# A change to a kernel

A Trainium2 kernel in raw Bass. Each change is traced through the code before it is run; then its result is given, and at the end why.

## The inputs

From the reference program:

~~~python
kernel_name = 'mk_recurrent_d2_jaxref_r8_7d2e1e'
~~~

The reference program's inputs, by name, type and shape:

~~~text
L0_attn_Z: float32 [8, 512, 128]
L0_attn_in_proj_w: float32 [512, 128]
L0_attn_conv_w: float32 [256, 4]
L0_attn_conv_b: float32 [256]
L0_attn_x_proj_w: float32 [40, 256]
L0_attn_dt_proj_w: float32 [256, 8]
L0_attn_dt_proj_b: float32 [256]
L0_attn_A_log: float32 [256, 16]
L0_attn_D: float32 [256]
L0_attn_out_proj_w: float32 [128, 256]
L0_attn_mlp_w1: float32 [512, 128]
L0_attn_mlp_b1: float32 [512]
L0_attn_mlp_w2: float32 [128, 512]
L0_attn_mlp_b2: float32 [128]
L0_attn_norm1_w: float32 [128]
L0_ffn_Wg: float32 [128, 24]
L0_ffn_W1: float32 [24, 128, 512]
L0_ffn_b1: float32 [24, 512]
L0_ffn_W2: float32 [24, 512, 128]
L0_ffn_b2: float32 [24, 128]
L0_ffn_ln_hid_w: float32 [4, 512]
L0_ffn_ln_hid_b: float32 [4, 512]
L0_ffn_ln_out_w: float32 [128]
L0_ffn_ln_out_b: float32 [128]
L1_attn_gamma: float32 [128]
L1_attn_w_qkv: float32 [3072, 128]
L1_attn_w_out: float32 [128, 1024]
L1_ffn_wg: float32 [128, 128]
L1_ffn_we: float32 [128, 128, 128]
~~~

## The kernel

This version passes the check below. Parts that the changes do not touch are left out, as marked.

~~~python
from contextlib import ExitStack
import numpy as np
import concourse.bass as bass
from concourse import mybir
F32 = mybir.dt.float32
BF16 = mybir.dt.bfloat16
U32 = mybir.dt.uint32
ALU = mybir.AluOpType
ACT = mybir.ActivationFunctionType
AX_X = mybir.AxisListType.X
P = 128
B, L, D = 8, 512, 128
N_TOK = B * L
NT = N_TOK // P
TB = L // P
DI, DS, DTR, KC = 256, 16, 8, 4
HALF = DI // P
DFF = 512
FC = DFF // P
# ... lines 20 to 25 stand in the diff
        self.eng, self.sem, self.n = eng, sem, 0
    def __call__(self, ins):
        self.n += 1
# ... lines 29 to 31 left out
class Scope:
    def __init__(self, nc, ctx, tag):
        self.nc, self.ctx, self.tag = nc, ctx, tag
    def sb(self, name, shape, dt=F32):
        return self.ctx.enter_context(self.nc.sbuf_tensor(f"{self.tag}_{name}", shape, dt))
    def ps(self, name, shape, dt=F32):
        return self.ctx.enter_context(self.nc.psum_tensor(f"{self.tag}_{name}", shape, dt))
    def sem(self, name):
        return self.ctx.enter_context(self.nc.semaphore(f"{self.tag}_{name}"))
class Arena:
    def __init__(self, buf):
        self.buf, self.used = buf, 0
    def sb(self, name, shape, dt=F32):
        per_row = int(np.prod(shape[1:]))
        words = -(-per_row * mybir.dt.size(dt) // 4)
        part = self.buf[0:shape[0], self.used:self.used + words]
        self.used += words
        assert self.used <= self.buf.shape[1], name
        if dt is not F32:
            part = part.bitcast(dt)[:, 0:per_row]
        dims = "abcd"[:len(shape) - 1]
        return part.rearrange(f"p ({' '.join(dims)}) -> p {' '.join(dims)}", **dict(zip(dims, shape[1:])))
def bcast(ap, n):
    return ap.unsqueeze(2).broadcast_to([ap.shape[0], ap.shape[1], n])
class FirstBatch:
    def __init__(self, nc, ctx, w, xT, spare, scratch):
        self.nc, self.w, self.xT = nc, w, xT
        s = Scope(nc, ctx, "sc")
        self.bc3 = s.sb("bc3", [96, 2, L], BF16)
        self.dt = s.sb("dt", [P, 2, 2, L])
        self.u = s.sb("u", [P, 2, 2, L])
        self.negA = spare.sb("negA", [P, 2, DS])
        self.diagD = spare.sb("diagD", [P, HALF, P])
        self.logs = scratch.sb("logs", [P, HALF, 2, L])
        self.lost = scratch.sb("lost", [P, HALF, L])
        self.dtr = scratch.sb("dtr", [DTR, L])
        self.rest = self.logs[0:96, 0, 0, :]
        self.mid = self.logs[0:96, 0, 1, :].bitcast(BF16)[:, 0:L]
        self.chain = s.sem("first_chain")
        self.a_chain = s.sem("first_a_chain")
        self.exp_A = s.sem("exp_A")
        self.neg_A = s.sem("neg_A")
        self.diag_D = s.sem("diag_D")
        self.xp_ready = s.sem("xp_ready")
        self.dr_copied = s.sem("dr_copied")
        self.hi_copied = s.sem("hi_copied")
        self.mid_copied = s.sem("mid_copied")
        self.sum_ready = s.sem("sum_ready")
        self.bc_read = s.sem("bc_read")
        self.bc_done = s.sem("bc_done")
        self.dt_product = s.sem("dt_product")
        self.mag_read = s.sem("mag_read")
        self.ln_ready = s.sem("ln_ready")
        self.dt_done = s.sem("dt_done")
        self.u_ready = s.sem("u_ready")
# ... lines 87 to 100 left out
    def scalar_copies(self, act, p_x):
        act.wait_ge(self.xp_ready, 1)
        self.nc.scalar.activation(self.dtr[:, :], p_x[96:96 + DTR, :], ACT.Copy).then_inc(self.dr_copied, 1)
        self.nc.scalar.activation(self.bc3[:, 0, :], p_x[0:96, :], ACT.Copy).then_inc(self.hi_copied, 1)
    def scalar_mid(self, act):
        act.wait_ge(self.bc_read, 1)
        self.nc.scalar.activation(self.mid, self.rest, ACT.Copy)
        self.nc.scalar.activation(self.bc3[32:64, 0, :], self.rest[32:64, :], ACT.Copy).then_inc(self.mid_copied, 1)
    def scalar_logs(self, act, h, p_x):
        sc, logs, lost, bias = self.nc.scalar, self.logs[:, h], self.lost[:, h], self.w["dt_b"][:, h:h + 1]
# ... lines 111 to 114 left out
        sc.activation(lost[:, :], p_x, ACT.Abs, bias=bias).then_inc(self.mag_read, 1)
        act.wait_ge(self.mag_read, h + 1)
        sc.activation(logs[:, 0, :], lost[:, :], ACT.Exp, scale=-1.0).then_inc(self.a_chain, 1)
        act.wait_ge(self.a_chain, h + 1)
        sc.activation(lost[:, :], logs[:, 0, :], ACT.Identity, bias=1.0).then_inc(self.sum_ready, 1)
        sc.activation(logs[:, 1, :], logs[:, 0, :], ACT.Ln, bias=1.0).then_inc(self.ln_ready, 1)
# ... lines 121 to 125 left out
            ins = v.tensor_scalar(self.diagD[:, h, :], self.w["ident"], self.w["D"][:, h:h + 1], None, ALU.mult)
# ... lines 127 to 134 left out
    def vector_softplus(self, dve, h):
# ... lines 136 to 141 left out
        v.tensor_tensor(lost[:, :], logs[:, 1, :], lost[:, :], ALU.subtract).then_inc(self.chain, 1)
        dve.wait_ge(self.chain, 2 * h + 2)
        v.tensor_tensor(self.dt[:, 0, h, :], self.dt[:, 0, h, :], lost[:, :], ALU.add).then_inc(self.dt_done, 1)
# ... lines 145 to 151 stand in the diff
        mv = s.sb("mv", [P, NT, 2])
        nm = s.sb("nm", [P, NT])
        rstd = s.sb("rstd", [P, NT])
# ... lines 155 to 161 left out
        var_ready = s.sem("var_ready")
        root_ready = s.sem("root_ready")
        scale_ready = s.sem("scale_ready")
        normed = s.sem("normed")
        turned = s.sem("turned")
        evacuated = s.sem("evacuated")
# ... lines 168 to 173 stand in the diff
        activated_late = s.sem("activated_late")
        block = ctx.enter_context(nc.Block())
        def tiles(b):
            return slice(b * TB, (b + 1) * TB)
# ... lines 178 to 186 left out
        def _(sp):
            def load_x(h):
                sp.dma_start(x_rows[:, h * 8:(h + 1) * 8, :],
# ... lines 190 to 195 left out
                sp.dma_start(dst, src).then_inc(early_in, 16)
            for dst, src in late:
# ... lines 198 to 212 stand in the diff
                        out=xg[:, e, h, :], out_offset=None, in_=xn_dram.rearrange("p t d -> (p t) d"),
                        in_offset=bass.IndirectOffsetOnAxis(ap=r.tab[:, h, e:e + 1], axis=0),
                    ).then_inc(gathered1[e], 16)
        @block.vector
        def _(dve):
# ... lines 218 to 220 left out
            for g in range(B + 1):
                if g < B:
# ... lines 223 to 230 left out
                    v.tensor_scalar(rstd[:, tiles(g)], mv[:, tiles(g), 1], 1e-5, None, ALU.add).then_inc(var_ready, 1)
# ... lines 232 to 301 left out
        def scalar_steps(act):
# ... lines 303 to 308 left out
            for k, n in enumerate(order):
                b, e = divmod(n, 4)
                if on_vector(n):
                    act.wait_ge(product, k + 1)
                    nc.scalar.activation(xT[:, e, b * L:(b + 1) * L], pj[:, k % 3, :], ACT.Copy,
                                         scale=w["conv_cols"][:, e, KC - 1:KC]).then_inc(tapped, 1)
                    waiting.append(n)
                else:
                    act.wait_ge(product, k + 1)
                    if e < HALF:
                        nc.scalar.activation(xT[:, e, b * L:(b + 1) * L], pj[:, k % 3, :], ACT.Silu,
                                             bias=w["conv_b"][:, e:e + 1]).then_inc(activated, 1)
# ... lines 321 to 383 left out
PE_SLOTS, ACT_SLOTS, DVE_SLOTS = 4, 2, 2
# ... lines 385 to 710 left out
        eps = kept.eps
# ... lines 712 to 733 left out
        def tiles(b):
            return slice(b * TB, (b + 1) * TB)
# ... lines 736 to 751 left out
                    ins = nc.tensor.transpose(p_t[:, j * P:(j + 1) * P], z[:, b * TB + j, :], w["ident"])
# ... lines 753 to 899 left out
    def __init__(self, part, eps):
        kept = Arena(part)
        self.eps = eps
        self.acc = kept.sb("acc", [P, NT])
        self.root = kept.sb("root", [P, NT])
        self.rstd = kept.sb("rstd", [P, NT])
        self.nm = kept.sb("nm", [P, NT])
        self.norm1 = kept.sb("norm1", [P, D])
        self.ln_w = kept.sb("ln_w", [P, D])
        self.ln_b = kept.sb("ln_b", [P, D])
# ... lines 910 to 916 left out
class Routing0:
    CHUNK = 16
    GAPS = (3, 1, 4, 4)
    def __init__(self, nc, ctx, w, r, xnT, p_n, spare, over_rows):
        self.nc, self.w, self.r, self.xnT, self.p_n = nc, w, r, xnT, p_n
        s = Scope(nc, ctx, "r0")
        self.NCH = NT // self.CHUNK
        self.steps = NT // HG
        width = HG * E0
        self.lg = s.sb("lg", [P, NT, E0])
        self.ex = s.sb("ex", [P, NT, E0])
        self.mx = s.sb("mx", [P, NT, 8])
        self.ix = s.sb("ix", [P, NT, 8], U32)
        self.idx = s.sb("idx", [P, 2, NT])
        self.m = [s.sb(f"m{k}", [P, NT, E0], BF16) for k in range(2)]
        self.acc = [over_rows.sb(f"acc{k}", [P, self.steps + 1, width], BF16) for k in range(2)]
        self.loc = s.sb("loc", [P, 2, NT])
        self.valid = s.sb("valid", [P, 2, NT])
        self.A = [spare.sb(f"A{k}", [P, NT, CP], BF16) for k in range(2)]
        self.R = [over_rows.sb(f"R{k}", [P, NT, 2, E0], BF16) for k in range(2)]
        self.S = s.sb("S", [P, NT])
        self.d21 = s.sb("d21", [P, NT])
        self.g = s.sb("g", [P, 2, NT])
        self.den = s.sb("den", [P, NT])
        self.rows = s.sb("rows", [P, 2, NT])
        self.tabf = s.sb("tabf", [CP, HG, E0])
        self.p_l = s.ps("p_l", [P, 2, 512])
        self.p_t = s.ps("p_t", [CP, 512])
        self.chain = s.sem("chain")
        self.logits_made = s.sem("logits_made")
        self.logits_used = s.sem("logits_used")
        self.masks = s.sem("masks")
        self.counted = s.sem("counted")
        self.count_used = s.sem("count_used")
        self.shifted = s.sem("shifted")
        self.exps = s.sem("exps")
        self.onehots = s.sem("onehots")
        self.table = s.sem("table")
        self.tab_ready = s.sem("tab_ready")
        self.g_ready = s.sem("g_ready")
        self.g_turned = s.sem("g_turned")
        self.g_copied = s.sem("g_copied")
# ... lines 959 to 965 left out
    def tensor(self, pe):
# ... lines 967 to 970 left out
        for k in range(2):
            if k:
                yield from [None] * self.GAPS[1]
            for c in range(NCH):
# ... lines 975 to 984 left out
                if k:
                    total = acc[0][:, steps:steps + 1, :].broadcast_to([P, steps_c, HG * E0])
# ... lines 987 to 1004 left out
                ins = nc.tensor.transpose(self.p_l[0:E0, b % 2, j * P:(j + 1) * P], self.ex[:, b * TB + j, :], w["ident"])
# ... lines 1006 to 1018 left out
    def vector(self, dve):
        nc, w, r, v = self.nc, self.w, self.r, self.nc.vector
        lg, ex, mx, ix, idx, m, acc = self.lg, self.ex, self.mx, self.ix, self.idx, self.m, self.acc
        loc, valid, A, R, g, den, rows = self.loc, self.valid, self.A, self.R, self.g, self.den, self.rows
        TC, NCH, steps = self.CHUNK, self.NCH, self.steps
        link = Chain(dve, self.chain)
# ... lines 1025 to 1037 left out
        v.tensor_tensor(ex[:, :, :], lg[:, :, :], bcast(mx[:, :, 0], E0), ALU.subtract).then_inc(self.shifted, 1)
# ... lines 1039 to 1065 left out
        link(v.tensor_scalar(valid[:, :, :], loc[:, :, :], float(C0), None, ALU.is_lt))
        for k in range(2):
            link(v.tensor_tensor(A[k][:, :, :], w["iota"][:, 0:CP].unsqueeze(1).broadcast_to([P, NT, CP]),
                                 bcast(loc[:, k, :], CP), ALU.is_equal))
            v.tensor_scalar(R[k][:, :, 0, :], m[k][:, :, :], w["pcol"], None, ALU.mult)
            link(v.tensor_tensor(R[k][:, :, 1, :], m[k][:, :, :], bcast(w["iota"][:, 0:NT], E0), ALU.mult))
            if k == 0:
                yield
# ... lines 1074 to 1080 stand in the diff
                                  w["group_base"][:, 0:HG].unsqueeze(1).broadcast_to([P, steps, HG]), ALU.add)
        link(ins)
        link(v.tensor_copy(r.back[:, :, :], rows[:, :, :]))
        link(v.tensor_tensor(g[:, :, :], g[:, :, :], valid[:, :, :], ALU.mult))
        link(v.tensor_tensor(den[:, :], g[:, 0, :], g[:, 1, :], ALU.add))
        link(v.tensor_scalar(den[:, :], den[:, :], 1e-9, None, ALU.max))
        link(v.reciprocal(den[:, :], den[:, :]))
        for k in range(2):
            link(v.tensor_tensor(r.wk[:, k, :], g[:, k, :], den[:, :], ALU.mult))
# ... lines 1090 to 1092 left out
        link(v.tensor_scalar(self.tabf[:, :, :], pt[:, :, 0, :], float(NT), None, ALU.mult))
        link(v.tensor_tensor(self.tabf[:, :, :], self.tabf[:, :, :], pt[:, :, 1, :], ALU.add))
        link(v.tensor_copy(r.tab[:, :, :], self.tabf[:, :, :]))
        v.tensor_tensor(ex[:, :, :], m[0][:, :, :], bcast(r.wk[:, 0, :], E0), ALU.mult).then_inc(self.tab_ready, 1)
        dve.wait_ge(self.tab_ready, 1)
        link(v.tensor_tensor(lg[:, :, :], m[1][:, :, :], bcast(r.wk[:, 1, :], E0), ALU.mult))
        v.tensor_tensor(ex[:, :, :], ex[:, :, :], lg[:, :, :], ALU.add).then_inc(self.g_ready, 1)
        yield
class Moe0Experts:
    TILES = 2
    UNITS = NT // TILES
    AHEAD = 2
    WORDS = 10752
    def __init__(self, nc, ctx, w, r, arena, xn_dram, W1, y1_dram, r_dram, W2, y2_dram, gathered,
                 w1_in):
        self.nc, self.w, self.r = nc, w, r
        self.xn_rows = xn_dram.rearrange("p t d -> (p t) d")
        self.y1_dram, self.y1_rows = y1_dram, y1_dram.rearrange("h e c n -> (h e c) n")
        self.r_dram, self.r_rows = r_dram, r_dram.rearrange("p t n -> (p t) n")
        self.y2_dram, self.W1, self.W2 = y2_dram, W1, W2
        s = Scope(nc, ctx, "e")
        weights = Arena(arena[:, 0:3 * HID])
# ... lines 1115 to 1121 stand in the diff
        self.hb = middle.sb("hb", [P, 4, HID])
        self.ro = middle.sb("ro", [P, 6, HID])
# ... lines 1124 to 1142 stand in the diff
        self.combined = s.sem("combined")
        self.var_ready = s.sem("var_ready")
        self.scale_ready = s.sem("scale_ready")
# ... lines 1146 to 1153 left out
        self.w1_in = w1_in
        self.gathered1, self.gathered_y, self.gathered2 = gathered[0:4], gathered[4:8], gathered[8:11]
# ... lines 1156 to 1159 left out
    def sync(self, sp):
        for e in range(E0 + 1):
            if e < E0:
                if e >= 3:
                    sp.wait_ge(self.piece_made, 5 * (e - 2))
                    sp.dma_start(self.w1[:, e % 3, :], self.W1[e]).then_inc(self.w1_in[e % 3], 16)
            if e:
                f = e - 1
                sp.wait_ge(self.piece_read, 5 * (f + 1))
                sp.dma_start(self.y1_dram[:, f, :, :].rearrange("h c n -> c h n"),
                             self.out1[:, f % 2, :, :]).then_inc(self.stored1[f % 2], 16)
        sp.wait_ge(self.piece_made, 5 * E0)
        def load_w2(e):
            sp.dma_start(self.w2[:, e % 3, :, :],
                         self.W2[e].rearrange("(f p) d -> p f d", p=P)).then_inc(self.w2_in[e % 3], 16)
        for e in range(3):
            load_w2(e)
        for u in range(self.UNITS):
            t = u * self.TILES
            sp.wait_ge(self.r_ready, u + 1)
            sp.dma_start(self.r_dram[:, t:t + 2, :], self.ro[:, t % 6:t % 6 + 2, :]).then_inc(
                self.stored_r[(t // 2) % 3], 16)
        for e in range(E0):
# ... lines 1183 to 1186 left out
            sp.dma_start(self.y2_dram[:, e, :, :].rearrange("h c n -> c h n"),
# ... lines 1188 to 1190 left out
    def pool(self, pool):
        nc, r = self.nc, self.r
        def gather_x(e):
# ... lines 1194 to 1200 stand in the diff
                    in_offset=bass.IndirectOffsetOnAxis(ap=r.tab[:, h, e:e + 1], axis=0),
                ).then_inc(self.gathered1[e % 4], 16)
        def gather_y(u):
            for t in range(2 * u, min(2 * u + 2, NT)):
                if t >= 4:
                    pool.wait_ge(self.biased, t - 3)
                for k in range(2):
                    nc.gpsimd.indirect_dma_start(
                        out=self.yk[:, t % 4, k, :], out_offset=None, in_=self.y1_rows,
# ... lines 1210 to 1248 left out
        for i in range(3):
            pool.wait_ge(self.stored_r[i], 16 * len(range(i, self.UNITS, 3)))
# ... lines 1251 to 1256 left out
    def tensor(self, pe):
        nc, w, bank = self.nc, self.w, self.bank
        def turn(e):
            k = 5 * e
            if e:
# ... lines 1262 to 1268 stand in the diff
        for e in range(E0):
            for h in range(HG):
                k = 5 * e + 1 + h
                if h == 0:
                    pe.wait_ge(self.piece_read, 5 * e + 1)
                    pe.wait_ge(self.w1_in[e % 3], 16 * (e // 3 + 1))
                elif k >= 2:
                    pe.wait_ge(self.piece_read, k - 1)
                nc.tensor.matmul(bank[0:CP, k % 2, :], self.xgT[:, e % 2, h * CP:(h + 1) * CP],
                                 self.w1[:, e % 3, :], start=True, stop=True).then_inc(self.piece_made, 1)
# ... lines 1279 to 1282 left out
        for u in range(self.UNITS + 4):
            for slot in range(PE_SLOTS):
                t = 2 * u + slot
                if slot < 2 and t < NT:
                    if t < 2:
                        pe.wait_ge(self.piece_read, 5 * E0 - 1 + t)
                    else:
                        pe.wait_ge(self.combined, t - 1)
# ... lines 1291 to 1299 stand in the diff
        yield from [None] * PE_SLOTS
        def product(n):
# ... lines 1302 to 1311 left out
        for n in range(E0 * HG):
# ... lines 1313 to 1317 left out
            else:
                pe.wait_ge(self.combined, NT)
# ... lines 1320 to 1327 left out
    def scalar(self, act):
        nc, bank, ro = self.nc, self.bank, self.ro
        def copy_turned(e):
            act.wait_ge(self.piece_made, 5 * e + 1)
            nc.scalar.activation(self.xgT[:, e % 2, :], bank[:, 5 * e % 2, 0:HG * CP], ACT.Copy).then_inc(
                self.piece_read, 1)
        copy_turned(0)
        for e in range(E0):
            if e >= 2:
                act.wait_ge(self.stored1[e % 2], 16 * (e // 2))
# ... lines 1338 to 1367 stand in the diff
            yield
            act.wait_ge(self.newton, done + 1)
            nc.scalar.activation(square, y, ACT.Square, scale=0.5 ** 0.5).then_inc(self.newton, 1)
            yield
            act.wait_ge(self.newton, done + 2)
            for k in tiles:
                ins = nc.scalar.activation(self.stats[:, k, 0:1], self.stats[:, k, 0:1], ACT.Copy,
                                           scale=self.stats[:, k, 1:2])
# ... lines 1376 to 1378 left out
            nc.scalar.activation(square, square, ACT.Identity, scale=-1.0, bias=self.eps[:, 1:2]).then_inc(self.newton, 1)
            yield
            act.wait_ge(self.newton, done + 4)
            for k in tiles:
                ins = nc.scalar.activation(self.rstd[:, k:k + 1], self.rstd[:, k:k + 1], ACT.Copy,
                                           scale=self.stats[:, k, 0:1])
            ins.then_inc(self.newton, 1)
            yield
            act.wait_ge(self.newton, done + 5)
            for k in tiles:
# ... lines 1389 to 1396 stand in the diff
            if 4 <= u:
                n = u - 4
                act.wait_ge(self.weighted, n + 1)
                rows = ro[:, 2 * n % 6:2 * n % 6 + 2, :]
                nc.scalar.activation(rows, rows, ACT.Relu).then_inc(self.r_ready, 1)
            if 2 <= u < self.UNITS + 2:
# ... lines 1403 to 1406 left out
                for t in range(2 * n, 2 * n + 2):
                    nc.scalar.activation(ro[:, t % 6, :], self.hb[:, t % 4, :], ACT.Identity,
                                         scale=self.rstd[:, t:t + 1], bias=self.nm[:, t:t + 1]).then_inc(
# ... lines 1410 to 1412 left out
            root = iter(refine(n)) if 0 <= n < self.UNITS else iter(())
            next(root, None)
            if u < self.UNITS:
                for t in range(2 * u, 2 * u + 2):
# ... lines 1417 to 1428 stand in the diff
        yield from [None] * ACT_SLOTS
        def copy_out(e):
# ... lines 1431 to 1433 left out
            nc.scalar.activation(self.out2[:, e % 2, :, :].rearrange("p a b -> p (a b)"), bank[0:CP, 1, :],
                                 ACT.Copy).then_inc(self.out2_ready, 1)
        for e in range(E0):
            for h in range(HG):
# ... lines 1438 to 1441 left out
                nc.scalar.activation(self.rT[:, n % 3, :], bank[:, 0, 0:FC * CP], ACT.Copy).then_inc(self.rT_ready, 1)
# ... lines 1443 to 1447 left out
    def vector(self, dve):
        nc, r, v = self.nc, self.r, self.nc.vector
# ... lines 1450 to 1464 stand in the diff
    YK = 16
    def __init__(self, nc, ctx, w, r, y2_dram, xn_dram, xn_rows, s_rows, x_dram, x_rows, weights,
                 gathered, folds, kept, kept_loads, o_rows):
        self.nc, self.w, self.r = nc, w, r
        self.gathered, self.folds, self.kept, self.kept_loads, self.o = gathered, folds, kept, kept_loads, o_rows
        self.before = [16 * HG * E0 // 4] * 4 + [32 * NT // 4] * 4 + [16 * HG * E0 // 3] * 3 + [0] * 5
        self.y2_rows = y2_dram.rearrange("h e c n -> (h e c) n")
        self.xn_rows, self.s_rows, self.x_dram, self.x_rows = xn_rows, s_rows, x_dram, x_rows
        self.xn_dram = xn_dram
        self.out_weight, self.norm_weights, self.weights = weights[0], weights[1:4], weights[4:]
        s = Scope(nc, ctx, "e4")
        self.yk = s.sb("yk", [P, self.YK, 2, D])
        self.stats = s.sb("stats", [P, NT, 6])
        self.mv = s.sb("mv", [P, NT, 2])
        self.rstd, self.nm = kept.rstd, kept.nm
        self.bank = s.ps("bank", [P, 2, TB * D])
        self.chain = s.sem("chain")
        self.d_chain = s.sem("d_chain")
        self.p_chain = s.sem("p_chain")
        self.x_in = s.sem("x_in")
        self.out_in = s.sem("out_in")
        self.norm_in = s.sem("norm_in")
        self.weights_in = s.sem("weights_in")
        self.xn_in = [s.sem(f"xn_in{i}") for i in range(B)]
        self.biased = s.sem("biased")
        self.combined = s.sem("combined")
        self.var_ready = s.sem("var_ready")
        self.root_ready = s.sem("root_ready")
        self.scale_ready = s.sem("scale_ready")
        self.centred = s.sem("centred")
        self.weighted = s.sem("weighted")
        self.kept_in = s.sem("kept_in")
        self.folds_in = s.sem("folds_in")
        self.projected = None
        self.linked = 0
# ... lines 1500 to 1506 stand in the diff
            sp.dma_start(dst, src).then_inc(self.norm_in, 16)
        for b in range(1, 4):
            load_rows(b)
        for dst, src in self.weights:
# ... lines 1511 to 1513 left out
        sp.dma_start(self.x_rows[:, :, :], self.x_dram).then_inc(self.x_in, 16)
# ... lines 1515 to 1522 left out
    def pool(self, pool):
        nc, r, w = self.nc, self.r, self.w
        def gather(t):
            if t >= self.YK:
                pool.wait_ge(self.combined, t - self.YK + 1)
            for k in range(2):
# ... lines 1529 to 1531 left out
                ).then_inc(self.gathered[t % self.YK], 16)
# ... lines 1533 to 1546 left out
    def biases(self, pe, b):
        if b >= 2:
            pe.wait_ge(self.combined, TB * (b - 1))
# ... lines 1550 to 1558 left out
    def centre(self, act, first, end):
        act.wait_ge(self.scale_ready, first // self.HALF_TILES + 1)
        for t in range(first, end):
            self.nc.scalar.activation(self.o[:, t, :], self.o[:, t, :], ACT.Identity, scale=self.rstd[:, t:t + 1],
                                      bias=self.nm[:, t:t + 1]).then_inc(self.centred, 1)
    def link(self, dve, ins):
        self.linked += 1
        ins.then_inc(self.d_chain, 1)
        dve.wait_ge(self.d_chain, self.linked)
# ... lines 1568 to 1595 left out
        ins = v.tensor_scalar(self.nm[:, pair], self.mv[:, pair, 1], 1e-6, None, ALU.add)
# ... lines 1597 to 1600 left out
class OutputTail:
    CHUNKS = NT // 8
    def __init__(self, nc, ctx, kept, o_rows, scratch, s_rows, x_rows):
        self.nc, self.kept, self.o, self.s_rows, self.x_rows = nc, kept, o_rows, s_rows, x_rows
        self.sq = scratch[:, NT - TB:NT, :]
        s = Scope(nc, ctx, "ot")
        self.a_chain = s.sem("a_chain")
        self.root_ready = s.sem("root_ready")
        self.centred = s.sem("centred")
        self.p_chain = s.sem("p_chain")
        self.weighted = s.sem("weighted")
        self.weighted_late = s.sem("weighted_late")
        self.g_ready = s.sem("g_ready")
        self.s_ready = s.sem("s_ready")
        self.norm_copied = s.sem("norm_copied")
        self.norm_row = None
    def last_squares(self, act):
        nc, kept = self.nc, self.kept
        for t in range(NT - TB, NT):
            ins = nc.scalar.activation(self.sq[:, t % TB, :], self.s_rows[:, t, :], ACT.Square,
                                       accum_out=kept.acc[:, t:t + 1])
# ... lines 1622 to 1624 left out
        nc.scalar.activation(kept.root[:, t], kept.acc[:, t], ACT.Sqrt, scale=1.0 / D,
                             bias=kept.eps[:, 0:1]).then_inc(self.root_ready, 1)
# ... lines 1627 to 1635 left out
        rows = self.o[:, 8 * c:8 * c + 8, :]
# ... lines 1637 to 1696 left out
        stats = small.sb("stats", [P, NT, 6])
        mv = small.sb("mv", [P, NT, 2])
# ... lines 1699 to 1710 left out
        var_ready = s.sem("var_ready")
# ... lines 1712 to 1720 left out
        stored = [s.sem(f"stored{i}") for i in range(4)]
# ... lines 1722 to 1731 left out
        turned = s.sem("turned")
# ... lines 1733 to 1738 left out
        bank = beside.bank
        def tiles(b):
            return slice(b * TB, (b + 1) * TB)
# ... lines 1742 to 1766 left out
                    ins = nc.tensor.transpose(bank[:, j * P:(j + 1) * P], xn_rows[:, b * TB + j, :], w["ident"])
# ... lines 1768 to 2098 left out
class Moe1:
# ... lines 2100 to 2105 left out
    YK = 8
# ... lines 2107 to 2114 left out
        self.xn_rows = xn_dram.rearrange("p t d -> (p t) d")
        self.y_rows = y_dram.rearrange("e c f -> (e c) f")
        self.we_dram, self.out_dram, self.outputs_stored = we_dram, out_dram, stored
        self.o, self.s_rows, self.x_rows = lg, s_rows, x_rows
# ... lines 2119 to 2123 left out
        self.yk = self.m[0][:, :, :].rearrange("p t e -> p (t e)").bitcast(F32).rearrange(
            "p (t k d) -> p t k d", t=self.YK, k=2)
# ... lines 2126 to 2128 left out
        self.ex = s.sb("ex", [P, TB, E1])
# ... lines 2130 to 2132 left out
        self.idx, self.lo_e, self.hi_e, self.loc, self.valid, self.lo, self.rows, self.g = (
            s.sb(n, [P, 2, NT]) for n in ("idx", "lo_e", "hi_e", "loc", "valid", "lo", "rows", "g"))
        self.S, self.d21, self.nmx, self.den = (s.sb(n, [P, NT]) for n in ("S", "d21", "nmx", "den"))
        self.tabf = s.sb("tabf", [P, self.HI])
        self.xg = self.A[:, :, :, :, :].rearrange("p a k t l -> p (a k t l)").bitcast(F32).rearrange(
            "p (g d) -> p g d", d=D)
        self.xgT = s.sb("xgT", [P, 2, 4 * P])
        self.out = s.sb("out", [P, 2, 4, D])
        self.bank = s.ps("bank", [P, 512])
# ... lines 2142 to 2156 left out
        self.turned = s.sem("turned")
# ... lines 2158 to 2160 left out
        self.combined = s.sem("combined")
        self.g_ready = s.sem("g_ready")
        self.x_ready = s.sem("x_ready")
        self.w_in = [s.sem(f"w_in{i}") for i in range(2)]
        self.gathered = [s.sem(f"gathered{i}") for i in range(8)]
# ... lines 2166 to 2191 left out
        link = Chain(pool, self.p_chain)
# ... lines 2193 to 2252 left out
        nc, w, bank = self.nc, self.w, self.bank
# ... lines 2254 to 2293 left out
                ins = nc.tensor.transpose(bank[:, i * P:(i + 1) * P], self.xg[:, (4 * q + i) % 8, :], w["ident"])
# ... lines 2295 to 2345 left out
    def vector(self, dve):
        r, v = self.r, self.nc.vector
        link = Chain(dve, self.chain)
        mx, ix, bits, rows, g, den = self.mx, self.ix, self.bits, self.rows, self.g, self.den
# ... lines 2350 to 2388 left out
        def locate():
            valid, lo, loc = self.valid, self.lo, self.loc
# ... lines 2391 to 2417 left out
        def combine(u):
            for t in range(2 * u, 2 * u + 2):
# ... lines 2420 to 2422 left out
                v.scalar_tensor_tensor(out=o, in0=self.yk[:, t % self.YK, 1, :], scalar=r.wk[:, 1, t:t + 1], in1=o,
                                       op0=ALU.mult, op1=ALU.add).then_inc(self.combined, 1)
# ... lines 2425 to 2446 left out
        for b in range(B):
            t = slice(b * TB, (b + 1) * TB)
            dve.wait_ge(self.g_ready, b // 2 + 1)
            dve.wait_ge(self.s_rows_added, NH * (b + 1))
            link(v.tensor_tensor(self.o[:, t, :], self.o[:, t, :], self.s_rows[:, t, :], ALU.mult))
            v.tensor_tensor(self.x_rows[:, t, :], self.x_rows[:, t, :], self.o[:, t, :], ALU.add).then_inc(
# ... lines 2453 to 2456 left out
def clear_semaphores(nc):
    released = sorted(int(n) for n in nc.released_uncleared_semaphores)
    with nc.Block() as block:
        @block.gpsimd
        def _(pool):
            first = released[0]
            for n, following in zip(released, released[1:] + [None]):
                if following != n + 1:
                    pool.sem_clear(range(first, n + 1))
                    first = following
def program(nc, a, out):
    with ExitStack() as top:
# ... lines 2469 to 2478 stand in the diff
        gathered = [G.sem(f"gathered{i}") for i in range(Moe0Output.YK)]
        w = {}
        def resident(scope, names):
            pairs = []
            for n in names:
                src = a[n]
                shape = list(src.shape)
                buf = scope.sb(n, [P] + shape[1:] if shape[0] == 1 else shape, src.dtype)
# ... lines 2487 to 2496 left out
        consts = resident(G, ["ident", "tri", "ones", "iota", "pcol", "group_base"])
# ... lines 2498 to 2500 left out
        state = G.sb("state", [P, 3 * NT * D])
        rows, xn_rows, s_rows = (state[:, k * NT * D:(k + 1) * NT * D].rearrange("p (t d) -> p t d", d=D)
                                 for k in range(3))
        xT = G.sb("xT", [P, 2, N_TOK])
# ... lines 2505 to 2513 left out
        with ExitStack() as moe:
            F = Scope(nc, moe, "moe")
            r = Routing()
            r.tab = F.sb("tab", [CP, HG, E0], U32)
            r.back = F.sb("back", [P, 2, NT], U32)
            r.wk = F.sb("wk", [P, 2, NT])
            r.GT = F.sb("GT", [64 + E0, GT_BATCHES * L])
            fw = resident(F, ["wg0", "b1_experts", "ln_w", "ln_b"])
            H = Scope(nc, moe, "mamba")
            mw = resident(H, ["xproj_T", "dt_T", "dt_b", "A_log", "D", "sel"])
            with ExitStack() as scan:
# ... lines 2525 to 2534 stand in the diff
                    xnT = I.sb("xnT", [P, B, PAD])
                    pt = I.ps("pt", [P, 2, L])
# ... lines 2537 to 2543 stand in the diff
            ow = resident(F, ["out_T", "norm1", "w1_T", "b1", "b2_experts", "w2_T", "b2"])
            ending = Moe0Output(nc, moe, w, r, y2_dram, xn_dram, xn_rows, s_rows, a["x"], rows, ow,
                                gathered, folds, kept, kept_loads, o_rows)
            mamba_output_stage(nc, w, xT, xn_rows, s_rows, ending, kept)
        clear_semaphores(nc)
        with ExitStack() as l1:
            H = Scope(nc, l1, "l1")
            r = Routing()
            r.tab = H.sb("tab", [P, 1, E1 // 4], U32)
            r.back = H.sb("back", [P, 2, NT], U32)
            r.wk = H.sb("wk", [P, 2, NT])
# ... lines 2555 to 2560 left out
            moe = Moe1(nc, l1, w, r, xn_rows, xn1_dram, a["we"], y3_dram, s_rows, rows, out, outputs_stored)
            attention_stage(nc, w, xaT, M, N, V1, qkv, a["wo"], rows, xn_rows, s_rows, xn1_dram, l1w, tail, moe)
def laid_out(i):
    c = np.ascontiguousarray
    bf16 = np.dtype("bfloat16")
    def striped(b):
        rows = np.zeros((64 + E0, b.shape[1]), b.dtype)
# ... lines 2568 to 2575 left out
    return {
# ... lines 2577 to 2606 left out
        "ident": np.eye(P, dtype=np.float32),
        "mask_wide": c(np.concatenate([np.zeros((P, 3 * P), np.float32),
                                       np.triu(np.ones((P, P), np.float32), 1) * np.float32(1e30)], axis=1)),
        "tri": np.triu(np.ones((P, P), np.float32), 1).astype(bf16),
# ... lines 2611 to 2617 stand in the diff
    import concourse.bacc as bacc
    from concourse.bass_utils import run_bass_kernel_spmd
    nc = bacc.Bacc("TRN2", target_bir_lowering=False, num_devices=1)
    arrays = laid_out({n: np.asarray(v) for n, v in inputs.items()})
    a = {n: nc.dram_tensor(n, v.shape, mybir.dt.from_np(v.dtype), kind="ExternalInput").ap() for n, v in arrays.items()}
# ... lines 2623 to 2627 left out
~~~

## The check

Each version is built for the chip and then run in the instruction-level simulator with its race detector on. The run must end, and the outputs must be finite and agree with the reference within bounds. A version can fail by a data race, a semaphore race, a deadlock, NaN or inf, wrong values, a read of memory that it has not written, or a refusal by the build. The simulator fills memory that was never written with NaN and refuses most reads of bytes that still belong to an earlier tile.

## Change 1, to the kernel above

~~~diff
--- before.py
+++ after.py
@@ -20,6 +20,7 @@
 PAD = L + KC - 1
 HG, E0, C0, HID = 4, 24, 86, 512
 CP = 96
+XW = D + E0
 E1, C1 = 128, 32
 class Chain:
     def __init__(self, eng, sem):
@@ -145,7 +146,7 @@
         dve.wait_ge(self.dt_done, h + 1)
         v.tensor_tensor(self.u[:, 0, h, :], self.dt[:, 0, h, :], self.xT[:, h, 0:L], ALU.mult).then_inc(self.u_ready, 1)
 def front_stage(nc, w, src_dram, xn_dram, x_rows, xn_rows, xnT, xT, z, pt, routing, early, late, first,
-                W1, w1, w1_in, r, xg, gathered1):
+                W1, w1, w1_in, r, xg, gathered1, zero_rows, spare_rows):
     with ExitStack() as ctx:
         s = Scope(nc, ctx, "fr")
         stats = s.sb("stats", [P, NT, 6])
@@ -168,6 +169,9 @@
         stored = s.sem("stored")
         folded = s.sem("folded")
         product = s.sem("product")
+        gates_stored = s.sem("gates_stored")
+        zeroed = s.sem("zeroed")
+        zeros_stored = s.sem("zeros_stored")
         tapped = s.sem("tapped")
         convolved = s.sem("convolved")
         activated = s.sem("activated")
@@ -198,15 +202,24 @@
                 sp.dma_start(dst, src).then_inc(late_in, 16)
             for b in range(B):
                 sp.wait_ge(normed, b + 1)
-                sp.dma_start(xn_dram[:, tiles(b), :], xn_rows[:, tiles(b), :]).then_inc(stored, 16)
+                sp.dma_start(xn_dram[:, tiles(b), 0:D], xn_rows[:, tiles(b), :]).then_inc(stored, 16)
             for e in range(3):
                 sp.dma_start(w1[:, e, :], W1[e]).then_inc(w1_in[e], 16)
+            sp.wait_ge(zeroed, 1)
+            for rows in spare_rows:
+                sp.dma_start(rows, zero_rows[:, 0:rows.shape[1]]).then_inc(zeros_stored, 16)
+            sp.wait_ge(routing.g_ready, 1)
+            sp.dma_start(xn_dram[:, :, D:XW], routing.ex[:, :, :]).then_inc(gates_stored, 16)
+            sp.wait_ge(zeros_stored, 16 * len(spare_rows))
+            sp.wait_ge(gates_stored, 16)
             sp.wait_ge(stored, 16 * B)
             sp.wait_ge(late_in, 16 * len(late))
         @block.gpsimd
         def _(pool):
             pool.wait_ge(stored, 16 * B)
+            nc.gpsimd.memset(zero_rows, 0.0).then_inc(zeroed, 1)
             pool.wait_ge(routing.tab_ready, 1)
+            pool.wait_ge(gates_stored, 16)
             for e in range(Moe0Experts.AHEAD):
                 for h in range(HG):
                     nc.gpsimd.indirect_dma_start(
@@ -1074,7 +1087,8 @@
         v.memset(self.S[:, :], 0.0).then_inc(self.onehots, 1)
         link(v.scalar_tensor_tensor(out=rows[:, :, :], in0=idx[:, :, :], scalar=float(CP), in1=loc[:, :, :],
                                     op0=ALU.mult, op1=ALU.add))
-        link(v.tensor_tensor(rows[:, :, :], rows[:, :, :], valid[:, :, :], ALU.mult))
+        link(v.scalar_tensor_tensor(out=rows[:, :, :], in0=rows[:, :, :], scalar=-float(E0 * CP),
+                                    in1=valid[:, :, :], op0=ALU.add, op1=ALU.mult))
         for k in range(2):
             ins = v.tensor_tensor(rows[:, k, :].rearrange("p (a b) -> p a b", b=HG),
                                   rows[:, k, :].rearrange("p (a b) -> p a b", b=HG),
@@ -1115,7 +1129,7 @@
         self.w1 = weights.sb("w1", [P, 3, HID])
         self.w2 = self.w1.rearrange("p r (f d) -> p r f d", f=FC)
         first, middle, second = (Arena(arena[:, 3 * HID:]) for _ in range(3))
-        self.xg = first.sb("xg", [CP, 4, HG, D])
+        self.xg = first.sb("xg", [CP, 4, HG, XW])
         self.xgT = first.sb("xgT", [P, 2, HG * CP])
         self.out1 = first.sb("out1", [CP, 2, HG, HID])
         self.yk = middle.sb("yk", [P, 4, 2, HID])
@@ -1124,19 +1138,20 @@
         self.rg = second.sb("rg", [CP, 3, HG, HID])
         self.rT = second.sb("rT", [P, 3, FC * CP])
         self.out2 = second.sb("out2", [CP, 2, HG, D])
-        self.stats = s.sb("stats", [P, NT, 6])
-        self.mv = s.sb("mv", [P, NT, 2])
+        self.stats = s.sb("stats", [P, NT, 3])
+        self.total = s.sb("total", [P, NT])
+        self.square = s.sb("square", [P, NT])
         self.rstd = s.sb("rstd", [P, NT])
         self.nm = s.sb("nm", [P, NT])
-        self.diag = s.sb("diag", [P, 2, 2, P])
+        self.squares = s.sb("squares", [P, HID])
         self.eps = s.sb("eps", [P, 2])
         self.eps_set = s.sem("eps_set")
         self.newton = s.sem("newton")
         self.log_ready = s.sem("log_ready")
         self.bank = s.ps("bank", [P, 2, 512])
         self.scanned = self.u_ready = None
-        self.diag_ready = s.sem("diag_ready")
         self.chain = s.sem("chain")
+        self.mean_ready = s.sem("mean_ready")
         self.piece_made = s.sem("piece_made")
         self.piece_read = s.sem("piece_read")
         self.biased = s.sem("biased")
@@ -1194,7 +1209,7 @@
             if e >= E0:
                 return
             if e >= 4:
-                pool.wait_ge(self.piece_made, 5 * (e - 4) + 1)
+                pool.wait_ge(self.piece_read, 5 * (e - 3))
             for h in range(HG):
                 nc.gpsimd.indirect_dma_start(
                     out=self.xg[:, e % 4, h, :], out_offset=None, in_=self.xn_rows,
@@ -1262,7 +1277,7 @@
                 pe.wait_ge(self.piece_read, k - 1)
             pe.wait_ge(self.gathered1[e % 4], 16 * HG * (e // 4 + 1))
             for g in range(HG):
-                ins = nc.tensor.transpose(bank[:, k % 2, g * CP:(g + 1) * CP], self.xg[:, e % 4, g, :],
+                ins = nc.tensor.transpose(bank[:, k % 2, g * CP:(g + 1) * CP], self.xg[:, e % 4, g, 0:D],
                                           w["ident"][0:CP, 0:CP])
             ins.then_inc(self.piece_made, 1)
         turn(0)
@@ -1291,9 +1306,8 @@
                     nc.tensor.matmul(bank[:, t % 2, :], gate_rows(self.r.GT, t), expert_biases(w["b1_experts"], t),
                                      start=True, stop=False)
                     pe.wait_ge(self.gathered_y[t % 4], 32 * (t // 4 + 1))
-                    pe.wait_ge(self.diag_ready, t + 1)
                     for k in range(2):
-                        ins = nc.tensor.matmul(bank[:, t % 2, :], self.diag[:, t % 2, k, :], self.yk[:, t % 4, k, :],
+                        ins = nc.tensor.matmul(bank[:, t % 2, :], w["ident"], self.yk[:, t % 4, k, :],
                                                start=False, stop=(k == 1))
                     ins.then_inc(self.biased, 1)
                 yield
@@ -1338,30 +1352,22 @@
             for h in range(HG):
                 k = 5 * e + 1 + h
                 act.wait_ge(self.piece_made, k + 1)
-                nc.scalar.activation(self.out1[:, e % 2, h, :], bank[0:CP, k % 2, :], ACT.Copy).then_inc(
-                    self.piece_read, 1)
+                nc.scalar.activation(self.out1[:, e % 2, h, :], bank[0:CP, k % 2, :], ACT.Copy,
+                                     scale=self.xg[:, e % 4, h, D + e:D + e + 1]).then_inc(self.piece_read, 1)
                 if h == 1:
                     yield
             if e + 1 < E0:
                 copy_turned(e + 1)
             yield
-        def diagonals(t):
-            if t < NT:
-                if t >= 2:
-                    act.wait_ge(self.biased, t - 1)
-                for k in range(2):
-                    ins = nc.scalar.activation(self.diag[:, t % 2, k, :], self.w["ident"], ACT.Copy,
-                                               scale=self.r.wk[:, k, t:t + 1])
-                ins.then_inc(self.diag_ready, 1)
         def refine(n):
             t = slice(2 * n, 2 * n + 2)
             tiles = range(2 * n, 2 * n + 2)
-            y, var, square, less = self.rstd[:, t], self.stats[:, t, 1], self.stats[:, t, 0], self.stats[:, t, 2]
+            y, var, square = self.rstd[:, t], self.stats[:, t, 1], self.stats[:, t, 0]
             done = 5 * n
             act.wait_ge(self.var_ready, 2 * n + 2)
-            nc.scalar.activation(y, self.mv[:, t, 1], ACT.Ln, bias=self.eps[:, 0:1]).then_inc(self.log_ready, 1)
-            nc.scalar.activation(var, self.mv[:, t, 1], ACT.Identity, bias=self.eps[:, 0:1])
-            nc.scalar.activation(less, self.mv[:, t, 0], ACT.Copy, scale=-1.0)
+            nc.scalar.activation(y, self.square[:, t], ACT.Ln, scale=1.0 / HID,
+                                 bias=self.eps[:, 0:1]).then_inc(self.log_ready, 1)
+            nc.scalar.activation(var, self.square[:, t], ACT.Identity, scale=1.0 / HID, bias=self.eps[:, 0:1])
             yield
             act.wait_ge(self.log_ready, n + 1)
             nc.scalar.activation(y, y, ACT.Exp, scale=-0.5).then_inc(self.newton, 1)
@@ -1389,8 +1395,6 @@
                 ins = nc.scalar.activation(self.nm[:, k:k + 1], self.stats[:, k, 2:3], ACT.Copy,
                                            scale=self.rstd[:, k:k + 1])
             ins.then_inc(self.scale_ready, 1)
-        diagonals(0)
-        diagonals(1)
         act.wait_ge(self.eps_set, 1)
         yield from [None] * ACT_SLOTS
         for u in range(self.UNITS + 4):
@@ -1417,12 +1421,17 @@
                     act.wait_ge(self.biased, t + 1)
                     if t >= 4:
                         act.wait_ge(self.centred, t - 3)
-                        act.wait_ge(self.var_ready, t - 3)
-                    nc.scalar.activation(self.hb[:, t % 4, :], bank[:, t % 2, :], ACT.Copy).then_inc(
-                        self.combined, 1)
+                    nc.scalar.activation(self.hb[:, t % 4, :], bank[:, t % 2, :], ACT.Identity,
+                                         accum_out=self.total[:, t:t + 1]).then_inc(self.combined, 1)
                     next(root, None)
-                    diagonals(t + 2)
+                    act.wait_ge(self.combined, t + 1)
+                    nc.scalar.activation(self.stats[:, t, 2:3], self.total[:, t:t + 1], ACT.Copy,
+                                         scale=-1.0 / HID).then_inc(self.mean_ready, 1)
                     next(root, None)
+                    act.wait_ge(self.mean_ready, t + 1)
+                    nc.scalar.activation(self.squares[:, :], self.hb[:, t % 4, :], ACT.Square,
+                                         bias=self.stats[:, t, 2:3],
+                                         accum_out=self.square[:, t:t + 1]).then_inc(self.var_ready, 1)
             for _ in root:
                 pass
             yield
@@ -1450,15 +1459,7 @@
         link = Chain(dve, self.chain)
         link(v.memset(self.eps[:, 0:1], 1e-6))
         v.memset(self.eps[:, 1:2], 1.5).then_inc(self.eps_set, 1)
-        yield from [None] * (DVE_SLOTS * (E0 + 1))
-        for u in range(self.UNITS + 4):
-            if 1 <= u <= self.UNITS:
-                for t in range(2 * u - 2, 2 * u):
-                    dve.wait_ge(self.combined, t + 1)
-                    link(v.bn_stats(self.stats[:, t, :], self.hb[:, t % 4, :]))
-                    v.bn_aggr(self.mv[:, t, :], self.stats[:, t, :]).then_inc(self.var_ready, 1)
-            yield
-            yield
+        yield
 class Moe0Output:
     HALF_TILES = NT // 2
     CHUNKS = NT // 8
@@ -1500,7 +1501,7 @@
     def sync(self, sp):
         def load_rows(b):
             t = slice(b * TB, (b + 1) * TB)
-            sp.dma_start(self.xn_rows[:, t, :], self.xn_dram[:, t, :]).then_inc(self.xn_in[b], 16)
+            sp.dma_start(self.xn_rows[:, t, :], self.xn_dram[:, t, 0:D]).then_inc(self.xn_in[b], 16)
         sp.dma_start(*self.out_weight).then_inc(self.out_in, 16)
         load_rows(0)
         for dst, src in self.norm_weights:
@@ -2469,10 +2470,10 @@
         G = Scope(nc, top, "g")
         def dram(name, shape):
             return nc.dram_tensor(name, shape, F32, kind="Internal").ap()
-        xn_dram = dram("xn_scratch", [P, NT, D])
-        y1_dram = dram("y1_scratch", [HG, E0, CP, HID])
+        xn_dram = dram("xn_scratch", [P, NT, XW])
+        y1_dram = dram("y1_scratch", [HG, E0 + 1, CP, HID])
         r_dram = dram("r_scratch", [P, NT, HID])
-        y2_dram = dram("y2_scratch", [HG, E0, CP, D])
+        y2_dram = dram("y2_scratch", [HG, E0 + 1, CP, D])
         xn1_dram = dram("xn1_scratch", [P, NT, D])
         y3_dram = dram("y3_scratch", [E1, C1, D])
         outputs_stored = G.sem("outputs_stored")
@@ -2525,10 +2526,12 @@
                 z = Scope(nc, scan, "scan").sb("z", [P, NT, DI])
                 A_words = 2 * NT * CP // 2
                 spare = Arena(s_rows.rearrange("p t d -> p (t d)")[:, A_words:])
-                first = FirstBatch(nc, scan, w, xT, spare, Arena(xn_rows.rearrange("p t d -> p (t d)")))
+                over_xn = Arena(xn_rows.rearrange("p t d -> p (t d)"))
+                first = FirstBatch(nc, scan, w, xT, spare, over_xn)
+                zero_rows = over_xn.sb("zeros", [HG, HID])
                 w1_in = [G.sem(f"w1_in{i}") for i in range(3)]
                 w1 = Arena(state[:, 0:3 * HID]).sb("w1", [P, 3, HID])
-                xg = Arena(state[:, 3 * HID:]).sb("xg", [CP, 4, HG, D])
+                xg = Arena(state[:, 3 * HID:]).sb("xg", [CP, 4, HG, XW])
                 with ExitStack() as inp:
                     I = Scope(nc, inp, "inp")
                     iw = resident(I, ["in_T", "conv_rows", "conv_cols", "conv_b"])
@@ -2537,7 +2540,8 @@
                     routing = Routing0(nc, inp, w, r, xnT, pt, Arena(s_rows.rearrange("p t d -> p (t d)")),
                                        Arena(state[:, 3 * HID:NT * D]))
                     front_stage(nc, w, a["x"], xn_dram, rows, xn_rows, xnT, xT, z, pt, routing,
-                                consts + fw[0:1] + iw, mw + fw[1:], first, a["W1"], w1, w1_in, r, xg, gathered[0:4])
+                                consts + fw[0:1] + iw, mw + fw[1:], first, a["W1"], w1, w1_in, r, xg, gathered[0:4],
+                                zero_rows, (y1_dram[:, E0, 0, :], y2_dram[:, E0, 0, :]))
                 experts = Moe0Experts(nc, scan, w, r, state[:, 0:Moe0Experts.WORDS], xn_dram,
                                       a["W1"], y1_dram, r_dram, a["W2"], y2_dram, gathered, w1_in)
                 scan_stage(nc, w, xT, z, spare, first, experts)
@@ -2611,7 +2615,7 @@
         "ones": np.ones((P, P), bf16),
         "iota": np.tile(np.arange(P, dtype=np.float32), (P, 1)),
         "pcol": np.arange(P, dtype=np.float32)[:, None].copy(),
-        "group_base": np.tile(np.arange(HG, dtype=np.float32) * (E0 * CP), (P, 1)),
+        "group_base": np.tile(np.arange(HG, dtype=np.float32) * ((E0 + 1) * CP) + E0 * CP, (P, 1)),
         "sel": c(sel.reshape(96, 2 * DS * P)),
     }
 def kernel(**inputs):
~~~

### Trace

1. The diff, hunk by hunk.
 - `XW = D + E0` = 128 + 24 = 152.
 - `front_stage` gains `zero_rows`, `spare_rows` and the semaphores `gates_stored`, `zeroed`, `zeros_stored`. SP stores zeros and the gates, and Pool gets a memset and one wait.
 - `rows` becomes `(rows - 2304) * valid`.
 - `xg` widens to `[CP, 4, HG, XW]`; `stats` shrinks to 3 columns; `total`, `square`, `squares`, `mean_ready` appear; `diag`, `mv`, `diag_ready` go.
 - `gather_x` waits on `piece_read`; the transpose reads `0:D`; the y matmuls use `w["ident"]`.
 - ACT scales `out1` by the gate column and makes mean and variance itself; the DVE statistics go.
 - The load of `xn_rows` takes `0:D`; DRAM scratches grow; `over_xn` carries `zeros`; `group_base` changes.

2. Row numbers. Valid, h=1, e=3, loc=5: (293 - 2304)*1 + 2400 + 2304 = 2693, and (1*25+3)*96+5 = 2693. Invalid: 0 + 4704 = (25+24)*96, the spare slot of group 1. `spare_rows` is `[:, E0, 0, :]` of both y scratches, shape [4, 512] and [4, 128], which matches `zero_rows[:, 0:rows.shape[1]]`. All values are exact in fp32. SP waits for both zero stores before its block ends. The indexing agrees.

3. Gates. `xn_dram[:, :, D:XW]` takes `routing.ex` after `g_ready` 1, when `ex` holds m0*wk0 + m1*wk1. Pool waits `gates_stored` 16 before gathering whole 152-wide rows, and `stored` covers the `0:D` part. Does SP block something DVE needs for `g_ready`? SP has already issued the normed stores and the W1 loads, and its `zeroed` wait needs only Pool after `stored` 128. There is no cycle here.

4. ACT reading `self.xg[:, e % 4, h, D + e:D + e + 1]`. PE waits `gathered1` before its transposes, ACT waits a `piece_made` after that, so the gathered bytes are ordered. Reuse at e=4: `piece_read >= 5`, the copy of the turned block and four outputs of expert 0. At e=23: 100, all five of experts 0 to 19, which includes slot 3's previous user 19. The slot is free.

5. Arena sums, in words. `first`: 2432 + 768 + 4096 = 7296, and with 1536 it ends at 8832, below 10752. `spare` starts at 8192 + 3072 = 11264. The front `xg` spans 1536 to 3968; the two early experts fill 1216 words over `acc0`, `acc1` and part of `R0`, after `tab_ready`, which follows the table's read. The space holds.

6. The shift of `xgT`. Slot 0 was at 3584 to 3968, and is now at 3968 to 4352. `xn_rows` begins at 4096, where `logs` lies. Can ACT's `copy_turned(0)` meet a late user of `logs`? Which stage runs the last `vector_softplus` stands in omitted lines; slot 1 and `out1` overlapped the scratch already. This stays open.

7. ACT statistics, t=0: `combined` 1 guards `total`, `mean_ready` 1 guards `stats[:, 0, 2:3]`, and `var_ready` then rises to 1. `refine(0)` needs `var_ready` 2, after t=1. Is it started in a later unit? Previously DVE produced those at u=1 from `combined`, and the consumers at `2 <= u` need rstd, so the refinement belongs to a later unit. The hidden assignment of n is not printed, but the same ACT order must already put it after `combined` of its tiles. Variance is square/512 plus 1e-6 and nm is -mean*rstd; both agree with the former formulas. At t=4, `hb` slot 0 is rewritten after `centred` 1; its Square read is earlier on the strict FIFO of ACT.

8. The y1 combination: k=0 and 1 with an fp32 identity add rows already multiplied by their gates. Dropped tokens add zero rows. The removed `diag_ready` wait protected only `diag`. `GT` biases are unchanged.

9. `zero_rows` placement. `over_xn` has used `logs` 2*2*512 = 2048, `lost` 2*512 = 1024, `dtr` 512, giving 3584. `zeros` takes 512 more: words 3584 to 4095 of `xn_rows`, partitions 0 to 3. At 128 words a tile these are tiles 28 to 31, exactly batch 7. It fits to the last word.

10. Who uses these words when Pool runs `nc.gpsimd.memset(zero_rows, 0.0)`? Pool has waited only `stored >= 16 * B`. SP's store of batch 7 waits only `normed` 8, and its completion proves that the writer of xn and the DMA's read are done. PE must also turn the normalised rows into `xnT` for the projection; `normed` is the signal for that, `turned` the answer, and the attention stage transposes `xn_rows[:, b * TB + j, :]` by identity. The front's own transpose line is omitted. No printed wait on `turned`, `evacuated` or any PE semaphore precedes the memset on Pool or the store on SP.

11. Is there a transitive order? Batch 7: `normed` 8 releases SP and PE independently. SP's DMA to `stored` 128 to Pool's memset is one branch; PE's transposes of tiles 28 to 31 are the other. The overview page of the Trainium skill says that engines run in parallel and are ordered only by semaphores. The next Pool wait, `routing.tab_ready`, would imply that all logits, and so all of `xnT`, were made, but it stands after the memset. The DMA latency makes the transposes likely to be earlier, but that is not an ordering.

12. Weighing. Routing, gating, the gate-column reuse and the statistics close. The memset over batch 7 has no edge from the PE read of the same bytes; the moved `xgT` slot is a second, weaker possibility of the same kind. The forecast is an unordered access to SBUF, reported by the race detector in the front stage. What stays uncertain is the unseen transpose line and its waits.

Verdict before the run: it fails with a data race (chance of passing: 35 in 100).

### Result

The version failed with a data race.

~~~text
RaceCondition: Single-core race (core 0)
WRITE(g_state) without proper synchronization with prior op READ(g_state) which is PE instruction #53, but this WRITE is only synchronized with PE instructions through #40.
Prior Instruction I-603 :  PE Matmult wait:S[fr_evacuated]>=6 out=[dt.float32@inp_pt_set+512:[[1024, 128], [1, 128]]] in=[dt.float32@g_ident_set:[[128, 128], [1, 128]], dt.float32@g_state_set+7680:[[12288, 128], [1, 128]]] start_tensor_calc=True stop_tensor_calc=True is_transpose=True tile_size=(128, 128) tile_position=(0, 0) 
Current Instruction I-108 :  PL Memset wait:S[fr_stored]>=128 out=[dt.float32@g_state_set+7680:[[12288, 4], [1, 512]]] mode=Const constant=0  update:S[fr_zeroed]++1
~~~

## Trying a fix

Steps 10 and 11 found this fault. PE #53, I-603, reads `g_state` from word 7680, tile 28 of batch 7; Pool's Memset I-108 waits only `fr_stored` 128 and is ordered through PE #40. The memset needs an edge from PE's transposes. The printed `routing.tab_ready` wait supplies it without guessing the count of `turned`.

~~~diff
--- before.py
+++ after.py
@@ -218,6 +218,6 @@
         def _(pool):
             pool.wait_ge(stored, 16 * B)
+            pool.wait_ge(routing.tab_ready, 1)
             nc.gpsimd.memset(zero_rows, 0.0).then_inc(zeroed, 1)
-            pool.wait_ge(routing.tab_ready, 1)
             pool.wait_ge(gates_stored, 16)
             for e in range(Moe0Experts.AHEAD):
~~~

`tab_ready` follows the routing table, which needs every logit and so every transpose of `xn_rows`; PE keeps its order, so the memset comes after I-603. SP now waits longer at `zeroed`, but it has already issued the stores and loads, and `tab_ready` needs none of its later steps, so no cycle arises. The remaining risk is a second race that the first one hid, such as the moved `xgT` over `logs`, or a fault in the new ACT statistics. Chance of passing: 80 in 100.

The patched version passed the check.

The run confirms that the memset placed after `routing.tab_ready` is ordered behind PE's transposes; the patched version was not run on a chip. That path rests on left-out routing lines, which the try stated without "likely". The patch mends the fault but adds more order than needed: the memset and the zero stores lose their overlap with the routing. A wait on `turned` before the memset is the narrower place, with its increment left out.

## Why change 1 failed

Engines run in parallel and only semaphores order them, as the Trainium skill's architecture page states; a wait that stands after an instruction does not hold that instruction back. Before the change Pool wrote nothing over `xn_rows` in the printed front block, so its wait on `stored` had only the gathers to protect. A chip could be harmed too: a memset that wins leaves zeros in the rows PE transposes.

The trace in hindsight. The forecast was right, and by the real cause. Steps 9, 10 and 11 decided it, and they hold. Step 10 inferred the transpose, whose line is left out, and the message confirms it.

Step 6 left the moved `xgT` slot open on omitted lines, and step 7 left the refinement's n open. The patched version keeps both the `xgT` layout and the statistics code unchanged and passes, so neither was a fault that the check reports; the omitted lines that order them are still not shown. Step 11's remark that the transposes are likely earlier is a guess, and no run measured it.

To carry over. When new scratch is placed over a buffer that looks finished, list every engine or DMA that reads or writes the old bytes, the writing engine included, and find for each a wait, a chain of waits or an explicit drain that orders its last access before the new write. A completed store proves that its DMA has read the bytes; it says nothing of a PE read that runs beside it.
